# Deferred residual and logit steps in the log-space FFN and the router, and the attention normalisation split over two engines

A Trainium2 kernel in raw Bass, reviewed for correctness before it was run.

## The reference

~~~python
import numpy as np
import jax
import jax.numpy as jnp
def _softmax(x, axis=-1):
    return jax.nn.softmax(x, axis=axis)
def _gelu(x):
    return jax.nn.gelu(x, approximate=True)
def _silu(x):
    return jax.nn.silu(x)
def _sigmoid(x):
    return jax.nn.sigmoid(x)
def _layernorm(x, axis=-1, eps=1e-05):
    m = jnp.mean(x, axis=axis, keepdims=True)
    v = jnp.var(x, axis=axis, keepdims=True)
    return (x - m) / jnp.sqrt(v + eps)
def _scatter_add(tgt, idx, src, axis=0):
    return tgt.at[idx].add(src)
def _segment_sum(src, seg, n):
    return jax.ops.segment_sum(src, seg, n)
kernel_name = 'mk_gnn_ffn_d2_gnn_r32_912afb'
def setup_inputs(seed: int=0):
    np.random.seed(seed)
    _w = jnp.asarray
    def _rec_inputs():
        import jax
        import jax.numpy as jnp
        _gk = jax.random.key(seed)
        x = 0.0009128 + 1.001 * jax.random.normal(jax.random.fold_in(_gk, 1), (3125, 256), jnp.float32)
        src = jax.random.randint(jax.random.fold_in(_gk, 2), (50000,), 0, 3125, jnp.int32)
        dst = jnp.minimum((3125 * jax.random.uniform(jax.random.fold_in(_gk, 3), (50000,)) ** 2.0).astype(jnp.int32), 99999)
        _o = jnp.argsort(dst, stable=True)
        src = src[_o]
        dst = dst[_o]
        edge_attr_3 = -0.000563758 + 1.00031 * jax.random.normal(jax.random.fold_in(_gk, 12), (50000, 3), jnp.float32)
        return (x, src, dst, edge_attr_3)
    x, src, dst, edge_attr_3 = _rec_inputs()
    def _L0_gnn_setup():
        import jax, jax.numpy as jnp
        import numpy as np
        MUL = 64
        N_NODES = 10000
        N_EDGES = 10000
        DIM = MUL + 3 * MUL
        SQ3 = float(np.sqrt(3.0))
        INV_MUL = float(1.0 / np.sqrt(MUL))
        INV_TP = float(1.0 / np.sqrt(2 * MUL))
        def _split(f):
            return (f[:, :MUL], f[:, MUL:].reshape(f.shape[0], MUL, 3))
        def _lin(x0, x1, w0, w1):
            return (x0 @ w0 * INV_MUL, jnp.einsum('eum,uv->evm', x1, w1) * INV_MUL)
        def _fctp(x0, x1, sh1, w00, w11, w01, w10):
            dot = jnp.einsum('eum,em->eu', x1, sh1) / SQ3
            out0 = (x0 @ w00 + dot @ w11) * INV_TP
            out1 = (jnp.einsum('eu,uv->ev', x0, w01)[:, :, None] * sh1[:, None, :] + jnp.einsum('eum,uv->evm', x1, w10)) * INV_TP
            return (out0, out1)
        def _forward(atom_feature, edge_vector, weights, edge_index):
            ls0, ls1, ld0, ld1, t1_00, t1_11, t1_01, t1_10, t2_00, t2_11, t2_01, t2_10, lh0, lh1, lsc = weights
            src, dst = (edge_index[0], edge_index[1])
            r = edge_vector / (jnp.linalg.norm(edge_vector, axis=-1, keepdims=True) + 1e-12)
            sh1 = SQ3 * r
            x0, x1 = _split(atom_feature)
            s0, s1 = _lin(x0[src], x1[src], ls0, ls1)
            d0, d1 = _lin(x0[dst], x1[dst], ld0, ld1)
            h0, h1 = _fctp(s0, s1, sh1, t1_00, t1_11, t1_01, t1_10)
            h0, h1 = _lin(h0, h1, lh0, lh1)
            sc = jax.nn.leaky_relu(h0) @ lsc * INV_MUL
            full = jnp.concatenate([sc, jnp.zeros((sc.shape[0], 3 * MUL), sc.dtype)], axis=-1)
            act = jax.nn.softmax(full, axis=-1)
            o0, o1 = _fctp(h0, h1, sh1, t2_00, t2_11, t2_01, t2_10)
            tp2_flat = jnp.concatenate([o0, o1.reshape(o1.shape[0], 3 * MUL)], axis=-1)
            msgs = act * tp2_flat
            agg = jax.ops.segment_sum(msgs, dst, num_segments=atom_feature.shape[0])
            return atom_feature + agg
        _WNAMES = ['lin_src_w0', 'lin_src_w1', 'lin_dst_w0', 'lin_dst_w1', 'tp1_w00', 'tp1_w11', 'tp1_w01', 'tp1_w10', 'tp2_w00', 'tp2_w11', 'tp2_w01', 'tp2_w10', 'lin_hidden_w0', 'lin_hidden_w1', 'lin_scalar_w']
        key = jax.random.key(seed)
        ks = jax.random.split(key, 18)
        inp = {n: jax.random.normal(ks[i], (MUL, MUL), jnp.float32) for i, n in enumerate(_WNAMES)}
        inp['atom_feature'] = jax.random.normal(ks[15], (N_NODES, DIM), jnp.float32)
        inp['edge_vector'] = jax.random.normal(ks[16], (N_EDGES, 3), jnp.float32)
        inp['edge_index'] = jax.random.randint(ks[17], (2, N_EDGES), 0, N_NODES, dtype=jnp.int32)
        return inp
    _L0_gnn_all = _L0_gnn_setup()
    _L0_gnn_in = {k: v for k, v in _L0_gnn_all.items() if k in ('lin_src_w0', 'lin_src_w1', 'lin_dst_w0', 'lin_dst_w1', 'tp1_w00', 'tp1_w11', 'tp1_w01', 'tp1_w10', 'tp2_w00', 'tp2_w11', 'tp2_w01', 'tp2_w10', 'lin_hidden_w0', 'lin_hidden_w1', 'lin_scalar_w')}
    del _L0_gnn_all
    def _L0_ffn_setup():
        import jax, jax.numpy as jnp
        import numpy as np
        EPS = 1e-08
        key = jax.random.key(seed)
        kx, kw, kb = jax.random.split(key, 3)
        B, S, K, N = (64, 128, 256, 256)
        x = jax.random.normal(kx, (B, S, K), dtype=jnp.float32)
        bound_w = np.sqrt(6.0 / K) / np.sqrt(1.0 + 5.0)
        weight = jax.random.uniform(kw, (N, K), dtype=jnp.float32, minval=-bound_w, maxval=bound_w)
        bound_b = 1.0 / np.sqrt(K)
        bias = jax.random.uniform(kb, (N,), dtype=jnp.float32, minval=-bound_b, maxval=bound_b)
        return {'x': x, 'weight': weight, 'bias': bias}
    _L0_ffn_all = _L0_ffn_setup()
    _L0_ffn_in = {k: v for k, v in _L0_ffn_all.items() if k in ('weight', 'bias')}
    del _L0_ffn_all
    def _L1_gnn_setup():
        import jax, jax.numpy as jnp
        import numpy as np
        N_NODES = 50000
        N_EDGES = 25000
        DIM = 256
        HEADS = 8
        DIM_OUT = 32
        key = jax.random.key(seed)
        ks = jax.random.split(key, 9)
        s = 1.0 / np.sqrt(DIM)
        inner = HEADS * DIM_OUT
        return {'x': jax.random.normal(ks[0], (N_NODES, DIM), dtype=jnp.float32), 'Wq': jax.random.uniform(ks[1], (DIM, inner), jnp.float32, -s, s), 'bq': jax.random.uniform(ks[2], (inner,), jnp.float32, -s, s), 'Wk': jax.random.uniform(ks[3], (DIM, inner), jnp.float32, -s, s), 'bk': jax.random.uniform(ks[4], (inner,), jnp.float32, -s, s), 'Wv': jax.random.uniform(ks[5], (DIM, inner), jnp.float32, -s, s), 'bv': jax.random.uniform(ks[6], (inner,), jnp.float32, -s, s), 'src': jax.random.randint(ks[7], (N_EDGES,), 0, N_NODES), 'dst': jax.random.randint(ks[8], (N_EDGES,), 0, N_NODES)}
    _L1_gnn_all = _L1_gnn_setup()
    _L1_gnn_in = {k: v for k, v in _L1_gnn_all.items() if k in ('Wq', 'bq', 'Wk', 'bk', 'Wv', 'bv')}
    del _L1_gnn_all
    def _L1_ffn_setup():
        import jax, jax.numpy as jnp
        import numpy as np
        E = 8
        K = 2
        D = 256
        H = 512
        DOUT = 256
        EPS = 1e-05
        key = jax.random.key(seed)
        ks = jax.random.split(key, 9)
        s = 0.02
        return {'x': jax.random.normal(ks[0], (4, 256, D), jnp.float32), 'gamma': 1.0 + 0.05 * jax.random.normal(ks[1], (D,), jnp.float32), 'beta': 0.05 * jax.random.normal(ks[2], (D,), jnp.float32), 'Wr': 0.01 * jax.random.normal(ks[3], (D, E), jnp.float32), 'br': jnp.zeros((E,), jnp.float32), 'W1': s * jax.random.normal(ks[4], (E, D, H), jnp.float32), 'b1': s * jax.random.normal(ks[5], (E, H), jnp.float32), 'W2': s * jax.random.normal(ks[6], (E, H, DOUT), jnp.float32), 'b2': s * jax.random.normal(ks[7], (E, DOUT), jnp.float32)}
    _L1_ffn_all = _L1_ffn_setup()
    _L1_ffn_in = {k: v for k, v in _L1_ffn_all.items() if k in ('gamma', 'beta', 'Wr', 'br', 'W1', 'b1', 'W2', 'b2')}
    del _L1_ffn_all
    return {'x': x, 'src': src, 'dst': dst, 'edge_attr_3': edge_attr_3, 'L0_gnn_lin_src_w0': _L0_gnn_in['lin_src_w0'], 'L0_gnn_lin_src_w1': _L0_gnn_in['lin_src_w1'], 'L0_gnn_lin_dst_w0': _L0_gnn_in['lin_dst_w0'], 'L0_gnn_lin_dst_w1': _L0_gnn_in['lin_dst_w1'], 'L0_gnn_tp1_w00': _L0_gnn_in['tp1_w00'], 'L0_gnn_tp1_w11': _L0_gnn_in['tp1_w11'], 'L0_gnn_tp1_w01': _L0_gnn_in['tp1_w01'], 'L0_gnn_tp1_w10': _L0_gnn_in['tp1_w10'], 'L0_gnn_tp2_w00': _L0_gnn_in['tp2_w00'], 'L0_gnn_tp2_w11': _L0_gnn_in['tp2_w11'], 'L0_gnn_tp2_w01': _L0_gnn_in['tp2_w01'], 'L0_gnn_tp2_w10': _L0_gnn_in['tp2_w10'], 'L0_gnn_lin_hidden_w0': _L0_gnn_in['lin_hidden_w0'], 'L0_gnn_lin_hidden_w1': _L0_gnn_in['lin_hidden_w1'], 'L0_gnn_lin_scalar_w': _L0_gnn_in['lin_scalar_w'], 'L0_ffn_weight': _L0_ffn_in['weight'], 'L0_ffn_bias': _L0_ffn_in['bias'], 'L1_gnn_Wq': _L1_gnn_in['Wq'], 'L1_gnn_bq': _L1_gnn_in['bq'], 'L1_gnn_Wk': _L1_gnn_in['Wk'], 'L1_gnn_bk': _L1_gnn_in['bk'], 'L1_gnn_Wv': _L1_gnn_in['Wv'], 'L1_gnn_bv': _L1_gnn_in['bv'], 'L1_ffn_gamma': _L1_ffn_in['gamma'], 'L1_ffn_beta': _L1_ffn_in['beta'], 'L1_ffn_Wr': _L1_ffn_in['Wr'], 'L1_ffn_br': _L1_ffn_in['br'], 'L1_ffn_W1': _L1_ffn_in['W1'], 'L1_ffn_b1': _L1_ffn_in['b1'], 'L1_ffn_W2': _L1_ffn_in['W2'], 'L1_ffn_b2': _L1_ffn_in['b2']}
def reference(x, src, dst, edge_attr_3, L0_gnn_lin_src_w0, L0_gnn_lin_src_w1, L0_gnn_lin_dst_w0, L0_gnn_lin_dst_w1, L0_gnn_tp1_w00, L0_gnn_tp1_w11, L0_gnn_tp1_w01, L0_gnn_tp1_w10, L0_gnn_tp2_w00, L0_gnn_tp2_w11, L0_gnn_tp2_w01, L0_gnn_tp2_w10, L0_gnn_lin_hidden_w0, L0_gnn_lin_hidden_w1, L0_gnn_lin_scalar_w, L0_ffn_weight, L0_ffn_bias, L1_gnn_Wq, L1_gnn_bq, L1_gnn_Wk, L1_gnn_bk, L1_gnn_Wv, L1_gnn_bv, L1_ffn_gamma, L1_ffn_beta, L1_ffn_Wr, L1_ffn_br, L1_ffn_W1, L1_ffn_b1, L1_ffn_W2, L1_ffn_b2):
    import jax
    import jax.numpy as jnp
    def _L0_gnn_ref(atom_feature, edge_vector, lin_src_w0, lin_src_w1, lin_dst_w0, lin_dst_w1, tp1_w00, tp1_w11, tp1_w01, tp1_w10, tp2_w00, tp2_w11, tp2_w01, tp2_w10, lin_hidden_w0, lin_hidden_w1, lin_scalar_w, edge_index):
        import jax, jax.numpy as jnp
        import numpy as np
        MUL = 64
        N_NODES = 10000
        N_EDGES = 10000
        DIM = MUL + 3 * MUL
        SQ3 = float(np.sqrt(3.0))
        INV_MUL = float(1.0 / np.sqrt(MUL))
        INV_TP = float(1.0 / np.sqrt(2 * MUL))
        def _split(f):
            return (f[:, :MUL], f[:, MUL:].reshape(f.shape[0], MUL, 3))
        def _lin(x0, x1, w0, w1):
            return (x0 @ w0 * INV_MUL, jnp.einsum('eum,uv->evm', x1, w1) * INV_MUL)
        def _fctp(x0, x1, sh1, w00, w11, w01, w10):
            dot = jnp.einsum('eum,em->eu', x1, sh1) / SQ3
            out0 = (x0 @ w00 + dot @ w11) * INV_TP
            out1 = (jnp.einsum('eu,uv->ev', x0, w01)[:, :, None] * sh1[:, None, :] + jnp.einsum('eum,uv->evm', x1, w10)) * INV_TP
            return (out0, out1)
        def _forward(atom_feature, edge_vector, weights, edge_index):
            ls0, ls1, ld0, ld1, t1_00, t1_11, t1_01, t1_10, t2_00, t2_11, t2_01, t2_10, lh0, lh1, lsc = weights
            src, dst = (edge_index[0], edge_index[1])
            r = edge_vector / (jnp.linalg.norm(edge_vector, axis=-1, keepdims=True) + 1e-12)
            sh1 = SQ3 * r
            x0, x1 = _split(atom_feature)
            s0, s1 = _lin(x0[src], x1[src], ls0, ls1)
            d0, d1 = _lin(x0[dst], x1[dst], ld0, ld1)
            h0, h1 = _fctp(s0, s1, sh1, t1_00, t1_11, t1_01, t1_10)
            h0, h1 = _lin(h0, h1, lh0, lh1)
            sc = jax.nn.leaky_relu(h0) @ lsc * INV_MUL
            full = jnp.concatenate([sc, jnp.zeros((sc.shape[0], 3 * MUL), sc.dtype)], axis=-1)
            act = jax.nn.softmax(full, axis=-1)
            o0, o1 = _fctp(h0, h1, sh1, t2_00, t2_11, t2_01, t2_10)
            tp2_flat = jnp.concatenate([o0, o1.reshape(o1.shape[0], 3 * MUL)], axis=-1)
            msgs = act * tp2_flat
            agg = jax.ops.segment_sum(msgs, dst, num_segments=atom_feature.shape[0])
            return atom_feature + agg
        _WNAMES = ['lin_src_w0', 'lin_src_w1', 'lin_dst_w0', 'lin_dst_w1', 'tp1_w00', 'tp1_w11', 'tp1_w01', 'tp1_w10', 'tp2_w00', 'tp2_w11', 'tp2_w01', 'tp2_w10', 'lin_hidden_w0', 'lin_hidden_w1', 'lin_scalar_w']
        weights = (lin_src_w0, lin_src_w1, lin_dst_w0, lin_dst_w1, tp1_w00, tp1_w11, tp1_w01, tp1_w10, tp2_w00, tp2_w11, tp2_w01, tp2_w10, lin_hidden_w0, lin_hidden_w1, lin_scalar_w)
        return _forward(atom_feature, edge_vector, weights, edge_index)
    def _L0_ffn_ref(x, weight, bias):
        import jax, jax.numpy as jnp
        import numpy as np
        EPS = 1e-08
        orig_shape = x.shape
        K = weight.shape[1]
        xf = x.reshape(-1, K)
        log_x = jnp.log(jnp.abs(xf) + EPS)
        x_sign = jnp.sign(xf)
        log_w = jnp.log(jnp.abs(weight) + EPS)
        w_sign = jnp.sign(weight)
        mx = jnp.max(log_x, axis=-1, keepdims=True)
        mw = jnp.max(log_w, axis=-1, keepdims=True)
        acc = jnp.einsum('mk,nk->mn', jnp.exp(log_x - mx), jnp.exp(log_w - mw))
        log_out = jnp.log(acc) + mx + mw.T
        out_sign = jnp.sign(jnp.einsum('mk,nk->mn', x_sign, w_sign))
        out = out_sign * jnp.exp(log_out) + bias
        return out.reshape(orig_shape[:-1] + (weight.shape[0],))
    def _L1_gnn_ref(x, Wq, bq, Wk, bk, Wv, bv, src, dst):
        import jax, jax.numpy as jnp
        import numpy as np
        N_NODES = 50000
        N_EDGES = 25000
        DIM = 256
        HEADS = 8
        DIM_OUT = 32
        n = x.shape[0]
        q = (x @ Wq + bq).reshape(n, HEADS, DIM_OUT)
        k = (x @ Wk + bk).reshape(n, HEADS, DIM_OUT)
        v = (x @ Wv + bv).reshape(n, HEADS, DIM_OUT)
        scores = jnp.einsum('ehd,ehd->eh', q[src], k[dst]) / jnp.sqrt(jnp.asarray(DIM_OUT, dtype=x.dtype))
        m = jax.ops.segment_max(scores, dst, num_segments=n)
        m = jnp.where(jnp.isfinite(m), m, 0.0)
        e = jnp.exp(scores - m[dst])
        z = jax.ops.segment_sum(e, dst, num_segments=n)
        p = e / jnp.maximum(z[dst], 1e-16)
        out = jax.ops.segment_sum(v[src] * p[:, :, None], dst, num_segments=n)
        return out.reshape(n, HEADS * DIM_OUT)
    def _L1_ffn_ref(x, gamma, beta, Wr, br, W1, b1, W2, b2):
        import jax, jax.numpy as jnp
        import numpy as np
        E = 8
        K = 2
        D = 256
        H = 512
        DOUT = 256
        EPS = 1e-05
        mu = jnp.mean(x, axis=-1, keepdims=True)
        var = jnp.mean(jnp.square(x - mu), axis=-1, keepdims=True)
        xn = (x - mu) * jax.lax.rsqrt(var + EPS) * gamma + beta
        logits = jnp.einsum('bsd,de->bse', xn, Wr) + br
        top_vals, top_idx = jax.lax.top_k(logits, K)
        w = jax.nn.softmax(top_vals, axis=-1)
        w_full = jnp.einsum('bsk,bske->bse', w, jax.nn.one_hot(top_idx, E, dtype=w.dtype))
        y = jnp.zeros(x.shape[:-1] + (DOUT,), x.dtype)
        for e in range(E):
            h = jax.nn.gelu(jnp.einsum('bsd,dh->bsh', xn, W1[e]) + b1[e], approximate=False)
            y_e = jnp.einsum('bsh,hd->bsd', h, W2[e]) + b2[e]
            y = y + y_e * w_full[..., e, None]
        return y
    edge_index = jnp.stack([src, dst])
    x = x + _L0_gnn_ref(_layernorm(x, axis=-1), edge_attr_3, L0_gnn_lin_src_w0, L0_gnn_lin_src_w1, L0_gnn_lin_dst_w0, L0_gnn_lin_dst_w1, L0_gnn_tp1_w00, L0_gnn_tp1_w11, L0_gnn_tp1_w01, L0_gnn_tp1_w10, L0_gnn_tp2_w00, L0_gnn_tp2_w11, L0_gnn_tp2_w01, L0_gnn_tp2_w10, L0_gnn_lin_hidden_w0, L0_gnn_lin_hidden_w1, L0_gnn_lin_scalar_w, edge_index)
    x = x + _L0_ffn_ref(_layernorm(x, axis=-1)[None], L0_ffn_weight, L0_ffn_bias)[0]
    x = x + _L1_gnn_ref(_layernorm(x, axis=-1), L1_gnn_Wq, L1_gnn_bq, L1_gnn_Wk, L1_gnn_bk, L1_gnn_Wv, L1_gnn_bv, src, dst)
    x = x + _L1_ffn_ref(_layernorm(x, axis=-1)[None], L1_ffn_gamma, L1_ffn_beta, L1_ffn_Wr, L1_ffn_br, L1_ffn_W1, L1_ffn_b1, L1_ffn_W2, L1_ffn_b2)[0]
    return x
_drawn_inputs = setup_inputs
def setup_inputs(seed=0):
    import zlib
    import numpy as np
    out = dict(_drawn_inputs(seed))
    spreads = {'L1_ffn_br': (0.0, 0.8)}
    factors = {'L0_ffn_bias': 8.0,
     'L1_gnn_Wq': 5.858,
     'L1_gnn_bq': 64.0,
     'L1_gnn_Wk': 5.304,
     'L1_gnn_bk': 8.0,
     'L1_gnn_bv': 8.0,
     'L1_ffn_gamma': 8.0,
     'L1_ffn_beta': 8.0,
     'L1_ffn_Wr': 7.856,
     'L1_ffn_W1': 6.876,
     'L1_ffn_b1': 49.732,
     'L1_ffn_W2': 6.697,
     'L1_ffn_b2': 64.0}
    for name, (base, spread) in spreads.items():
        noise = np.random.default_rng([zlib.crc32(name.encode()), seed]).standard_normal(out[name].shape)
        drawn = base * np.exp(spread * noise) if base else spread * noise
        out[name] = jnp.asarray(drawn.astype(out[name].dtype))
    for name, factor in factors.items():
        out[name] = (out[name] * factor).astype(out[name].dtype)
    return out
~~~

## The kernel before

This version passed the check below.

Parts that the change does not touch are left out, as marked.

~~~python
import concourse.bass as bass
from concourse import mybir
from contextlib import ExitStack
F32 = mybir.dt.float32
BF16 = mybir.dt.bfloat16
I32 = mybir.dt.int32
U32 = mybir.dt.uint32
ALU = mybir.AluOpType
ACT = mybir.ActivationFunctionType
AX = mybir.AxisListType
P = 128
NODES = 3125
NT = 25
NPAD = NT * P
D = 256
MUL = 64
EDGES = 50000
ET = 400
EPAD = ET * P
GT = 4
NG = ET // GT
UN = 4
NI = NG // UN
STEPS = ET + NT - 1
SB = -(-STEPS // GT)
UA = 2
QUN = 10
RING = QUN * GT
T0W = 512
HEADS = 8
HD = 32
A = D + HEADS
C = 1.0 / 8.0
TP = 1.0 / 128.0 ** 0.5
SQ3 = 3.0 ** 0.5
BIG = 3.0e38
NE = 8
HID = 512
# ... lines 39 to 59 left out
def is_last(i, n=NT):
    return isinstance(i, int) and i == n - 1
def tile(t, i):
    if isinstance(i, int):
        return t[:, i, :]
# ... lines 65 to 71 left out
class Mem:
# ... lines 73 to 75 left out
    def sb(self, name, shape, dt=F32):
        return self.ctx.enter_context(self.nc.sbuf_tensor(f"{self.tag}_{name}", shape, dt))
    def ps(self, name, shape, dt=F32):
        return self.ctx.enter_context(self.nc.psum_tensor(f"{self.tag}_{name}", shape, dt))
    def sem(self, name):
        self.sems.append(self.nc.alloc_semaphore(name=f"{self.tag}_{name}"))
# ... lines 82 to 86 left out
FW = EPAD // P
SC = 8
SE = EPAD // SC
# ... lines 90 to 123 left out
def sort_edges(nc, d, k, flag):
    with ExitStack() as ctx:
# ... lines 126 to 141 left out
        S = m.sem
        raw_in, keyed, tied, counted, ranked, made, staged, carried, put, back, own = (S(n) for n in (
            "raw_in", "keyed", "tied", "counted", "ranked", "made", "staged", "carried", "put", "back", "own"))
        with nc.Block() as block:
            @block.gpsimd
            def _(e):
                unsorted = e.value_load(flag[0:1, 0:1], min_val=0, max_val=EPAD)
                with e.If(unsorted > 0):
# ... lines 150 to 163 left out
                    def scatter(t):
                        wait(e, put, t * 16)
                        e.wait_ge(carried, 2 * t + 1)
                        e.tensor_tensor(scr[:, 0:1], scr[:, 1:2], scr[:, 1:2], ALU.add).then_inc(carried, 1)
                        e.tensor_copy(row[:, :], tile(rows, t)).then_inc(staged, 1)
                        e.tensor_copy(at[:, :], cols(rank, t, 1)).then_inc(staged, 1)
                        e.wait_ge(staged, 2 * t + 2)
# ... lines 171 to 223 left out
def setup(nc, d, k):
    with ExitStack() as ctx:
# ... lines 226 to 259 left out
        W = {n: w[:, i, :] for i, n in enumerate(names)}
        with nc.Block() as block:
# ... lines 262 to 290 left out
            def _(e):
# ... lines 292 to 312 left out
                for c in range(4):
                    link(e.tensor_scalar(hit[:, :], ends[:, :], step_tile[:, c:c + 1], 0.0, ALU.is_le, ALU.add,
                                         accum_out=tcol[:, c:c + 1]))
                e.tensor_copy(tbc[:, :, :], tcol[:, :].unsqueeze(2).to_broadcast([P, 4, P])).then_inc(walk, 1)
                e.wait_ge(walk_pe, 2)
                link(e.tensor_copy(walk_i[:, :], ps_e[0:1, :]))
# ... lines 319 to 393 left out
def moments(nc, k, tag):
    with ExitStack() as ctx:
# ... lines 396 to 400 left out
        with nc.Block() as block:
            @block.vector
            def _(e):
                def stat(i, j, it):
                    e.bn_stats(tile(stats, i), tile(k["X"], i)).then_inc(st, 1)
                turns(stat, bufs=1, un=5)(e)
                def aggr(i):
                    wait(e, st, NT)
                    e.bn_aggr(tile(k["mv"], i), tile(stats, i)).then_inc(mv, 1)
                for i in range(NT):
                    aggr(i)
                e.wait_ge(mv, NT)
                e.tensor_scalar_add(var[:, :], k["mv"][:, :, 1], 1e-5).then_inc(ve, 1)
                e.wait_ge(sq, 1)
                e.reciprocal(k["rstd"][:, :], root[:, :]).then_inc(ve, 1)
            @block.scalar
            def _(e):
                e.wait_ge(ve, 1)
                e.activation(root[:, :], var[:, :], ACT.Sqrt).then_inc(sq, 1)
def nodes0(nc, d, k):
    with ExitStack() as ctx:
# ... lines 422 to 429 left out
        with nc.Block() as block:
            @block.vector
            def _(e):
                def body(i, j, it):
                    wait(e, stored[j], it * 16)
                    X = tile(k["X"], i)
# ... lines 436 to 500 left out
WALK = "the walk visits each edge tile and each node tile in order, in as many steps as it has"
# ... lines 502 to 523 left out
def edges0(nc, d, k):
    with ExitStack() as ctx:
        m = Mem(nc, ctx, "edges0")
        G = m.sb("G", [P, UN, GT, T0W])
# ... lines 528 to 532 left out
        XT = m.sb("XT", [P, 2, GT * P])
        HT = m.sb("HT", [P, 2, GT * P])
# ... lines 535 to 548 left out
        S = m.sem
# ... lines 550 to 558 left out
        with nc.Block() as block:
            @block.gpsimd
            def _(e):
                def direct(g, b):
# ... lines 563 to 567 left out
                    q = G[:, b, :, 448:512]
                    e.tensor_tensor(q, q, cols(k["s2"], g * GT, GT).unsqueeze(2).to_broadcast([P, GT, 64]), ALU.mult).then_inc(q_ok, 1)
                gathers(e, scr, scr_ok, staged, landed, d["tab0"], lambda b, j: G[:, b, j, :], stage,
                        lambda g: [(uv_ok, g - UN + 1), (o0_ok, g - UN + 1), (xt_ps, g - UN + 1)],
# ... lines 572 to 574 left out
            def _(e):
                e.memset(acc[:, :, :], 0.0).then_inc(acc_ok, 1)
                e.wait_ge(acc_ok, 1)
                def turn(g, b, it):
# ... lines 579 to 592 left out
                def weights(g, between):
                    e.wait_ge(en_ok, g + 1)
                    e.wait_ge(ex_ok, g + 1)
                    wait(e, rz_ok, g)
                    e.scalar_tensor_tensor(z[:, :], en[:, :], 192.0, zs[:, :], ALU.mult, ALU.add).then_inc(z_ok, 1)
                    e.wait_ge(z_ok, g + 1)
                    wait(e, m0_ok, g)
                    e.reciprocal(rz[:, :], z[:, :]).then_inc(rz_ok, 1)
                    e.wait_ge(rz_ok, g + 1)
                    wait(e, uv_ok, g)
                    wait(e, m1_ok, g)
                    e.tensor_tensor(enr[:, :], en[:, :], rz[:, :], ALU.mult).then_inc(enr_ok, 1)
                    between()
                    e.wait_ge(enr_ok, g + 1)
                    e.tensor_tensor(rr[:, :, :], tiles(k["r"], g * GT, GT),
                                    enr[:, :].unsqueeze(2).to_broadcast([P, GT, 3]), ALU.mult).then_inc(rr_ok, 1)
                def slot_of(g):
                    return (g % (RING // GT)) * GT
# ... lines 611 to 615 left out
                def scalar_part(g):
                    e.wait_ge(o0_ok, g + 1)
                    e.wait_ge(w_ok, g + 1)
                    e.tensor_tensor(tiles(ring, slot_of(g), GT)[:, :, 0:64], o0[:, :, :], ex[:, :, :], ALU.mult).then_inc(m0_ok, 1)
                def turned(g):
# ... lines 621 to 623 left out
                    e.tensor_tensor(o1[:, UA:GT, :, :], four(ps_p)[:, UA:GT, 64:128].unsqueeze(2).to_broadcast([P, n, 3, 64]),
                                    rr[:, UA:GT, :].unsqueeze(3).to_broadcast([P, n, 3, 64]), ALU.mult).then_inc(ud_ok, 1)
                def vector_part(g):
                    e.wait_ge(uv_ok, g + 1)
# ... lines 628 to 633 left out
                def add(blk, j, n):
                    e.wait_ge(sum_ps, blk * GT + j + 1)
                    e.wait_ge(acc_ok, blk * GT + j + 1)
                    e.tensor_tensor(place(acc, n, D), place(acc, n, D), ps_a[j][:, 0:D], ALU.add).then_inc(acc_ok, 1)
                def body(it, last=False):
                    for b in range(UN):
# ... lines 640 to 672 left out
            def _(e):
# ... lines 674 to 708 left out
                def body(it, last=False):
                    for b in range(UN):
# ... lines 711 to 714 left out
                        def between(h):
                            if not first:
                                for j in (2 * h, 2 * h + 1):
                                    aggregate(g - 2, b, j, slots[j])
                        if last and b == UN - 1:
                            products(g, b)
                            between(0)
# ... lines 722 to 734 left out
            def _(e):
# ... lines 736 to 744 left out
                def exps(g):
                    e.wait_ge(nm_ok, g + 1)
                    wait(e, m0_ok, g)
                    wait(e, z_ok, g)
                    wait(e, enr_ok, g)
                    for t in range(GT):
# ... lines 751 to 754 left out
                def weighted(g):
                    e.wait_ge(rz_ok, g + 1)
                    for t in range(GT):
                        x = e.activation(ex[:, t, :], ex[:, t, :], ACT.Identity, scale=rz[:, t:t + 1])
                    x.then_inc(w_ok, 1)
                def vectors(g, b):
                    e.wait_ge(enr_ok, g + 1)
# ... lines 762 to 770 left out
                def body(it, last=False):
                    for b in range(UN):
                        g = it * UN + b
                        if not last:
                            stage_sources(e, k, stage, g + UN, b, it + 1, landed, staged)
                        end = last and b == UN - 1
                        if not end:
                            inputs(g + 1, (b + 1) % UN)
# ... lines 779 to 791 left out
def lns(nc, d, k):
    EPS = 1e-8
    with ExitStack() as ctx:
        m = Mem(nc, ctx, "lns")
        w = m.sb("w", [P, 2, D])
        wa = m.sb("wa", [P, 2, D])
        ws = m.sb("ws", [P, 2, D], BF16)
        bias = m.sb("bias", [P, D])
        xn = m.sb("xn", [P, 2, D])
        at = m.sb("at", [P, 2, D])
        ab = m.sb("ab", [P, 2, D])
        wabs = m.sb("wabs", [P, 2, D])
        st = m.sb("st", [P, 2, D], BF16)
        sg = m.sb("sg", [P, 2, D])
        o = m.sb("o", [P, 2, D])
        o2 = m.sb("o2", [P, 2, D])
        ps_t = [m.ps(f"ps_t{i}", [P, 512]) for i in range(2)]
        ps_m = [m.ps(f"ps_m{i}", [P, 512]) for i in range(2)]
        ps_g = [m.ps(f"ps_g{i}", [P, 512]) for i in range(2)]
        S = m.sem
        ab_ok, wabs_ok = S("ab_ok"), S("wabs_ok")
        loaded, wa_ok, ws_ok, xn_ok, t_ps, at_ok, st_ok, y_ps, g_ps, sg_ok, o_ok, o2_ok, x_ok = (S(n) for n in (
            "loaded", "wa_ok", "ws_ok", "xn_ok", "t_ps", "at_ok", "st_ok", "y_ps", "g_ps", "sg_ok", "o_ok", "o2_ok", "x_ok"))
        with nc.Block() as block:
            @block.sync
            def _(e):
                e.dma_start(w[:, :, :], d["lnsT"].rearrange("(c p) n -> p c n", p=P)).then_inc(loaded, 16)
                e.dma_start(bias[:, :], d["lns_b"].to_broadcast([P, D])).then_inc(loaded, 16)
            @block.gpsimd
            def _(e):
                e.wait_ge(loaded, 32)
                e.wait_ge(wabs_ok, 1)
                e.tensor_scalar_add(wa[:, :, :], wabs[:, :, :], EPS).then_inc(wa_ok, 1)
            @block.vector
            def _(e):
                e.wait_ge(loaded, 32)
                def norm(i, j):
                    wait(e, t_ps, i - 1)
                    e.tensor_scalar(xn[:, j, :], tile(k["X"], i), cols(k["mvf"], i * 2, 1), cols(k["rstd"], i, 1),
                                    ALU.subtract, ALU.mult).then_inc(xn_ok, 1)
                def guard(i, j):
                    e.wait_ge(ab_ok, i + 1)
                    wait(e, y_ps, i - 1)
                    e.tensor_scalar_add(at[:, j, :], ab[:, j, :], EPS).then_inc(at_ok, 1)
                def body(i, j, it):
                    if not (isinstance(i, int) and i >= NT - 2):
                        norm(i + 2, j)
                    if not is_last(i):
                        guard(i + 1, 1 - j)
                    e.wait_ge(sg_ok, i + 1)
                    e.wait_ge(y_ps, i + 1)
                    wait(e, o2_ok, i - 1)
                    e.tensor_tensor(o[:, j, :], sg[:, j, :], ps_m[j][:, 0:D], ALU.mult).then_inc(o_ok, 1)
                    e.wait_ge(o_ok, i + 1)
                    wait(e, x_ok, i - 1)
                    e.tensor_tensor(o2[:, j, :], o[:, j, :], bias[:, :], ALU.add).then_inc(o2_ok, 1)
                    e.wait_ge(o2_ok, i + 1)
                    e.tensor_tensor(tile(k["X"], i), tile(k["X"], i), o2[:, j, :], ALU.add).then_inc(x_ok, 1)
                norm(0, 0)
                norm(1, 1)
                guard(0, 0)
                turns(body)(e)
            @block.tensor
            def _(e):
                e.wait_ge(wa_ok, 1)
                e.wait_ge(ws_ok, 1)
                def inputs(i, j):
                    e.wait_ge(xn_ok, i + 1)
                    wait(e, ab_ok, i - 1)
                    wait(e, st_ok, i - 1)
                    for c in range(2):
                        x = e.transpose(ps_t[j][:, c * P:(c + 1) * P], xn[:, j, c * P:(c + 1) * P], k["ident"][:, :])
                    x.then_inc(t_ps, 1)
                def body(i, j, it):
                    if not is_last(i):
                        inputs(i + 1, 1 - j)
                    e.wait_ge(st_ok, i + 1)
                    wait(e, sg_ok, i - 1)
                    for c in range(2):
                        x = e.matmul(ps_g[j][:, 0:D], st[:, j, c * P:(c + 1) * P], ws[:, c, :], start=c == 0, stop=c == 1)
                    x.then_inc(g_ps, 1)
                    e.wait_ge(at_ok, i + 1)
                    wait(e, o_ok, i - 1)
                    for c in range(2):
                        x = e.matmul(ps_m[j][:, 0:D], at[:, j, c * P:(c + 1) * P], wa[:, c, :], start=c == 0, stop=c == 1)
                    x.then_inc(y_ps, 1)
                inputs(0, 0)
                turns(body)(e)
            @block.scalar
            def _(e):
                e.wait_ge(loaded, 32)
                e.activation(wabs[:, :, :], w[:, :, :], ACT.Abs).then_inc(wabs_ok, 1)
                e.activation(ws[:, :, :], w[:, :, :], ACT.Sign).then_inc(ws_ok, 1)
                def inputs(i, j):
                    e.wait_ge(t_ps, i + 1)
                    wait(e, g_ps, i - 1)
                    e.activation(st[:, j, :], ps_t[j][:, 0:D], ACT.Sign).then_inc(st_ok, 1)
                    wait(e, at_ok, i - 1)
                    e.activation(ab[:, j, :], ps_t[j][:, 0:D], ACT.Abs).then_inc(ab_ok, 1)
                def body(i, j, it):
                    if not is_last(i):
                        inputs(i + 1, 1 - j)
                    e.wait_ge(g_ps, i + 1)
                    wait(e, o_ok, i - 1)
                    e.activation(sg[:, j, :], ps_g[j][:, 0:D], ACT.Sign).then_inc(sg_ok, 1)
                inputs(0, 0)
                turns(body)(e)
def qkv(nc, d, k):
    with ExitStack() as ctx:
# ... lines 901 to 908 left out
        S = m.sem
# ... lines 910 to 912 left out
        with nc.Block() as block:
            @block.sync
            def _(e):
                e.dma_start(w[:, :, :], d["wqkv"].rearrange("(c p) n -> p c n", p=P)).then_inc(loaded, 16)
                e.dma_start(bias[:, :], d["bqkv"].to_broadcast([P, 768])).then_inc(loaded, 16)
                def body(i, j, it):
                    e.wait_ge(row_ok, i + 1)
                    for n, name in enumerate(("qtab", "vtab")):
                        t = d[name].rearrange("(n p) c -> n p c", p=P)
                        dst = t[i, :, :] if isinstance(i, int) else t[bass.ds(i, 1), :, :].rearrange("a p c -> (a p) c")
                        e.dma_start(dst, row[:, j, n * D:(n + 1) * D]).then_inc(stored[j], 16)
                turns(body, bufs=4)(e)
                for j in range(4):
                    e.wait_ge(stored[j], 32 * len(range(j, NT, 4)))
            @block.gpsimd
            def _(e):
                e.memset(k["zeros"][:, :], 0.0).then_inc(zero_ok, 1)
                e.wait_ge(zero_ok, 1)
                e.dma_start(d["xg"].rearrange("(n p) c -> p n c", p=P),
                            k["zeros"][:, :].unsqueeze(1).to_broadcast([P, NX, D])).then_inc(k["zeroed"], 16)
            @block.vector
            def _(e):
                def norm(i, j):
                    wait(e, t_ps, i - 1)
                    e.tensor_scalar(xn[:, j, :], tile(k["X"], i), cols(k["mvf"], i * 2, 1), cols(k["rstd"], i, 1),
                                    ALU.subtract, ALU.mult).then_inc(xn_ok, 1)
                def body(i, j, it):
                    if not (isinstance(i, int) and i >= NT - 2):
                        norm(i + 2, j % 2)
                    e.wait_ge(y_ps, i + 1)
                    wait(e, stored[j], it * 32)
                    e.tensor_tensor(row[:, j, 0:D], ps_y[j % 2][:, 0:D], bias[:, 0:D], ALU.add)
                    e.tensor_tensor(tile(k["K"], i)[:, 0:D], ps_y[j % 2][:, D:2 * D], bias[:, D:2 * D], ALU.add)
                    e.tensor_tensor(row[:, j, D:2 * D], ps_y[j % 2][:, 512:768], bias[:, 512:768], ALU.add).then_inc(row_ok, 1)
                e.wait_ge(loaded, 32)
# ... lines 948 to 978 left out
def scores(nc, d, k):
    with ExitStack() as ctx:
        m = Mem(nc, ctx, "scores")
        Q = m.sb("Q", [P, QUN * GT, D])
# ... lines 983 to 1001 left out
        with nc.Block() as block:
# ... lines 1003 to 1007 left out
            def _(e):
# ... lines 1009 to 1012 left out
                def add(blk, i, j, t):
                    e.wait_ge(part_ok, blk + 1)
                    e.wait_ge(s_ok, blk * GT + j + 1)
                    s = cols(k["S"], t, HEADS)
                    e.tensor_tensor(s, s, part[:, i, j * HEADS:(j + 1) * HEADS], ALU.add).then_inc(s_ok, 1)
                def body(blk, b, it):
                    first = isinstance(blk, int) and blk == 0
# ... lines 1020 to 1061 left out
            def _(e):
# ... lines 1063 to 1070 left out
                QA = UN
# ... lines 1072 to 1074 left out
CH = 16
CT = ET // CH
CE = CT * P
def softmax_shift(nc, d, k):
    B = 1.0e38
    with ExitStack() as ctx:
        m = Mem(nc, ctx, "shift")
        ST = m.sb("ST", [P, CE])
        DT = m.sb("DT", [P, CE + 2])
        pen = m.sb("pen", [P, CE + 1])
        eq = m.sb("eq", [P, CE + 1])
        F = m.sb("F", [P, CE])
        R = m.sb("R", [P, CE])
# ... lines 1088 to 1109 left out
        with nc.Block() as block:
            @block.tensor
            def _(e):
# ... lines 1113 to 1123 left out
                e.wait_ge(side, 1)
                e.transpose(ps_e[0:HEADS, 0:P], hsel[:, :], k["ident"][:, :]).then_inc(pe, 1)
                e.wait_ge(side, 2)
                e.wait_ge(chain, 1)
# ... lines 1128 to 1138 left out
            def _(e):
                e.memset(down[:, :], 0.0).then_inc(made, 1)
                e.memset(up[:, :], 0.0).then_inc(made, 1)
                e.wait_ge(made, 2)
                e.tensor_copy(down[:, HEADS:P], k["ident"][:, 0:P - HEADS]).then_inc(made, 1)
                e.tensor_copy(up[:, 0:P - HEADS], k["ident"][:, HEADS:P]).then_inc(made, 1)
                e.iota(pi[:, 0:1], pattern=[[1, 1]], base=0, channel_multiplier=1).then_inc(made, 1)
            @block.scalar
            def _(e):
                e.activation(by4(D2), D4.unsqueeze(3).to_broadcast([P, CT, CH, HEADS]), ACT.Copy).then_inc(ordered, 1)
                for n, (a, j0, w) in enumerate(rounds):
                    to = DT[:, 1 + j0 * P:1 + (j0 + w) * P] if a == 0 else ST[:, j0 * P:(j0 + w) * P]
                    e.wait_ge(tr, n + 1)
                    e.activation(to, ps[n % 2][:, 0:w * P], ACT.Copy).then_inc(ev, 1)
                e.wait_ge(chain, 2)
                e.activation(F[:, :], R[:, :], ACT.Exp, scale=1.0 / HD ** 0.5).then_inc(ex_ok, 1)
                for n, (a, j0, w) in enumerate(rounds[half:]):
                    e.wait_ge(back, n + 1)
                    e.activation(S4[:, j0:j0 + w, :, :],
                                 ps[n % 2][:, 0:w * P].rearrange("p (j c h) -> p j c h", j=w, h=HEADS), ACT.Copy).then_inc(back_ev, 1)
            @block.vector
            def _(e):
# ... lines 1161 to 1170 left out
                link(e.tensor_copy(pf[:, :], pi[:, 1:3]))
                e.tensor_scalar(hsel[:, :], k["iota"][:, 0:HEADS], pf[:, 0:1], None, ALU.is_equal).then_inc(sel, 1)
                e.tensor_scalar(csel[:, :], k["iota"][:, 0:CH], pf[:, 1:2], None, ALU.is_equal).then_inc(sel, 1)
                e.wait_ge(sel, 2)
# ... lines 1175 to 1186 left out
                link(e.tensor_copy(ends[:, 2:3], R[:, 0:1]))
                e.tensor_tensor(spread[:, :, :], ends[:, :].unsqueeze(2).to_broadcast([P, 4, CH]),
                                csel[:, :].unsqueeze(1).to_broadcast([P, 4, CH]), ALU.mult).then_inc(chain, 1)
                e.wait_ge(pe, 2)
                e.tensor_copy(hselT[:, :], ps_e[0:HEADS, 0:P]).then_inc(side, 1)
                e.memset(carry[:, :, :], -B)
                e.wait_ge(pe, 3)
                link(e.tensor_copy(small[:, :, :], ps_e[0:HEADS, 128:192].rearrange("p (a c) -> p a c", a=4)))
                link(e.tensor_tensor_scan(carry[:, 0, 1:CH + 1], small[:, 1, :], small[:, 0, :], -B, ALU.add, ALU.max))
                link(e.tensor_tensor_scan(carry[:, 1, CH - 1::-1], small[:, 3, ::-1], small[:, 2, ::-1], -B, ALU.add, ALU.max))
# ... lines 1197 to 1199 left out
                link(e.tensor_tensor(pick[:, :, :], ps_e[:, 256:288].rearrange("p (a c) -> p a c", a=2),
                                     csel[:, :].unsqueeze(1).to_broadcast([P, 2, CH]), ALU.mult))
                link(e.tensor_reduce(init[:, :], pick[:, :, :], AX.X, ALU.add))
                link(e.tensor_tensor_scan(F[:, :], pen[:, 0:CE], ST[:, :], init[:, 0:1], ALU.add, ALU.max))
# ... lines 1204 to 1206 left out
def aggregate1(nc, d, k):
    with ExitStack() as ctx:
        m = Mem(nc, ctx, "agg1")
        V = m.sb("V", [P, QUN, GT, D])
# ... lines 1211 to 1216 left out
        staged, carried, msg_ok, p_ok, hot_ok, sum_ps, acc_ok = (
            m.sem(n) for n in ("staged", "carried", "msg_ok", "p_ok", "hot_ok", "sum_ps", "acc_ok"))
        acc = k["acc1"]
        with nc.Block() as block:
            @block.gpsimd
            def _(e):
                gathers(e, scr, carried, staged, landed, d["vtab"], lambda b, j: V[:, b, j, :], stage,
                        lambda g: [(msg_ok, g - QUN + 1)], un=QUN)
            @block.vector
            def _(e):
                e.memset(acc[:, :, :], 0.0).then_inc(acc_ok, 1)
                def hots(blk, b):
                    wait(e, sum_ps, blk * GT - GT)
                    one_hots(e, k, hot[:, b % 2, :, :], blk).then_inc(hot_ok, 1)
                def add(blk, j, n):
                    e.wait_ge(sum_ps, blk * GT + j + 1)
                    e.wait_ge(acc_ok, blk * GT + j + 1)
                    e.tensor_tensor(place(acc, n, A), place(acc, n, A), ps_a[j][:, 0:A], ALU.add).then_inc(acc_ok, 1)
                def walk(blk, n):
                    return list(walk_values(nc, e, k, "walk_n", blk, n))
                def body(it):
                    for b in range(QUN):
                        g = it * QUN + b
                        first = isinstance(g, int) and g == 0
                        if b % 2 == 0:
                            to = ([None] * GT + walk(g, 1)) if first else walk(g - 1, 2)
# ... lines 1243 to 1248 left out
                        slot = (g % (RING // GT)) * GT
                        p = cols(k["S"], g * GT * HEADS, GT * HEADS).rearrange("p (t h) -> p t h", h=HEADS)
                        e.tensor_copy(tiles(ring, slot, GT)[:, :, D:A], p).then_inc(p_ok, 1)
                        added(2)
                        e.wait_ge(landed[b], (it + 1) * 16 * GT)
                        e.tensor_tensor(tiles(ring, slot, GT)[:, :, 0:D].rearrange("p t (h c) -> p t h c", c=HD),
                                        V[:, b, :, :].rearrange("p t (h c) -> p t h c", c=HD),
                                        p.unsqueeze(3).to_broadcast([P, GT, HEADS, HD]), ALU.mult).then_inc(msg_ok, 1)
                        added(3)
                rolled(e, NG // QUN, body)
                for blk in range(NG, SB + 1):
                    to = walk_values(nc, e, k, "walk_n", blk - 1)
                    if blk < SB:
                        hots(blk, blk)
                    for j in range(GT):
                        add(blk - 1, j, to[j])
                e.wait_ge(acc_ok, SB * GT + 1)
            @block.scalar
            def _(e):
                def body(it):
                    for b in range(QUN):
                        stage_sources(e, k, stage, it * QUN + b, b, it, landed, staged)
                rolled(e, NG // QUN, body)
            @block.tensor
            def _(e):
                def block_of(blk, b):
                    slots = walk_values(nc, e, k, "walk_slot", blk)
                    for j in range(GT):
                        e.wait_ge(hot_ok, blk + 1)
                        if j == 0 and not (isinstance(blk, int) and blk >= NG):
                            e.wait_ge(msg_ok, blk + 1)
                            e.wait_ge(p_ok, blk + 1)
                        wait(e, acc_ok, blk * GT + j - GT + 2)
                        e.matmul(ps_a[j][:, 0:A], hot[:, b % 2, j, :], place(ring, slots[j], A), start=True, stop=True).then_inc(sum_ps, 1)
                def body(it):
                    for b in range(QUN):
                        block_of(it * QUN + b, b)
                rolled(e, NG // QUN, body)
                for blk in range(NG, SB):
                    block_of(blk, blk)
def add_acc1(nc, k):
    with ExitStack() as ctx:
        m = Mem(nc, ctx, "add1")
        z, rz = m.sb("z", [P, NT, HEADS]), m.sb("rz", [P, NT, HEADS])
        s = m.sem("s")
        acc = k["acc1"]
        with nc.Block() as block:
            @block.vector
            def _(e):
                e.tensor_scalar_max(z[:, :, :], acc[:, :, D:D + HEADS], 1e-16).then_inc(s, 1)
                e.wait_ge(s, 1)
                e.reciprocal(rz[:, :, :], z[:, :, :]).then_inc(s, 1)
                e.wait_ge(s, 2)
                v = acc[:, :, 0:D].rearrange("p n (h c) -> p n h c", c=HD)
                e.tensor_tensor(v, v, rz[:, :, :].unsqueeze(3).to_broadcast([P, NT, HEADS, HD]), ALU.mult).then_inc(s, 1)
                e.wait_ge(s, 3)
                e.tensor_tensor(k["X"][:, :, :], k["X"][:, :, :], acc[:, :, 0:D], ALU.add).then_inc(s, 1)
def route(nc, d, k):
    with ExitStack() as ctx:
        m = Mem(nc, ctx, "route")
        gb = k["gb"]
        wr = m.sb("wr", [P, 2, NE])
        br = m.sb("br", [P, NE])
        xn = m.sb("xn", [P, 2, D])
        xt = m.sb("xt", [P, 2, D])
        lg = m.sb("lg", [P, NT, NE])
        top = m.sb("top", [P, NT, 8])
        idx = m.sb("idx", [P, NT, 8], U32)
        idf = m.sb("idf", [P, NT, 2])
        df, ed, ep = (m.sb(n, [P, NT]) for n in ("df", "ed", "ep"))
        w0, w1 = k["w"][:, 0:NT], k["w"][:, NT:2 * NT]
        one = k["one"]
        ps_t = [m.ps(f"ps_t{i}", [P, 512]) for i in range(2)]
        ps_l = [m.ps(f"ps_l{i}", [P, 512]) for i in range(2)]
        S = m.sem
        loaded, xn_ok, t_ps, xt_ok, xc_ok, l_ps, lg_ok, top_ok, idx_ok, own, df_ok, ed_ok = (S(n) for n in (
            "loaded", "xn_ok", "t_ps", "xt_ok", "xc_ok", "l_ps", "lg_ok", "top_ok", "idx_ok", "own", "df_ok", "ed_ok"))
        with nc.Block() as block:
            @block.sync
            def _(e):
                e.dma_start(gb[:, 0, :], d["gamma"]).then_inc(loaded, 16)
                e.dma_start(gb[:, 1, :], d["beta"]).then_inc(loaded, 16)
                e.dma_start(wr[:, :, :], d["Wr"].rearrange("(c p) n -> p c n", p=P)).then_inc(loaded, 16)
                e.dma_start(br[:, :], d["br"].to_broadcast([P, NE])).then_inc(loaded, 16)
                e.dma_start(k["b1b2"][:, :], d["b1b2"].to_broadcast([P, NE * (HID + D)])).then_inc(k["w_in"], 16)
                e.dma_start(k["W1"][:, :, :, :], d["W1"].rearrange("x (c p) h -> p x c h", p=P)).then_inc(k["w_in"], 16)
                e.dma_start(k["W2"][:, :, :, :], d["W2"].rearrange("x (c p) h -> p x c h", p=P)).then_inc(k["w_in"], 16)
            @block.vector
            def _(e):
                def norm(i, j):
                    wait(e, t_ps, i - 1)
                    wait(e, xc_ok, i - 1)
                    e.tensor_scalar(xn[:, j, :], tile(k["X"], i), cols(k["mvf"], i * 2, 1), cols(k["rstd"], i, 1),
                                    ALU.subtract, ALU.mult).then_inc(xn_ok, 1)
                def body(i, j, it):
                    if not (isinstance(i, int) and i >= NT - 2):
                        norm(i + 2, j)
                    e.wait_ge(t_ps, i + 1)
                    wait(e, l_ps, i - 1)
                    for c in range(2):
                        e.tensor_scalar(xt[:, j, c * P:(c + 1) * P], ps_t[j][:, c * P:(c + 1) * P], gb[:, 0, c:c + 1],
                                        gb[:, 1, c:c + 1], ALU.mult, ALU.add).then_inc(xt_ok, 1)
                    e.wait_ge(l_ps, i + 1)
                    e.tensor_tensor(tile(lg, i), ps_l[j][:, 0:NE], br[:, :], ALU.add).then_inc(lg_ok, 1)
                e.wait_ge(loaded, 64)
                norm(0, 0)
                norm(1, 1)
                turns(body)(e)
                n = [0]
                def link(ins):
                    ins.then_inc(own, 1)
                    n[0] += 1
                    e.wait_ge(own, n[0])
                e.wait_ge(lg_ok, NT)
                for i in range(NT):
                    e.max(top[:, i, :], lg[:, i, :]).then_inc(top_ok, 1)
                for i in range(NT):
                    e.wait_ge(top_ok, i + 1)
                    e.max_index(idx[:, i, :], top[:, i, :], lg[:, i, :]).then_inc(idx_ok, 1)
                e.wait_ge(idx_ok, NT)
                link(e.tensor_copy(idf[:, :, :], idx[:, :, 0:2]))
                e.tensor_tensor(df[:, :], top[:, :, 1], top[:, :, 0], ALU.subtract).then_inc(df_ok, 1)
                e.wait_ge(ed_ok, 1)
                link(e.tensor_scalar_add(ep[:, :], ed[:, :], 1.0))
                link(e.reciprocal(w0, ep[:, :]))
                link(e.tensor_tensor(w1, ed[:, :], w0, ALU.mult))
                for r in range(2):
                    link(e.tensor_tensor(one[:, r, :, :], k["iota"][:, 0:NE].unsqueeze(1).to_broadcast([P, NT, NE]),
                                         idf[:, :, r].unsqueeze(2).to_broadcast([P, NT, NE]), ALU.is_equal))
            @block.tensor
            def _(e):
                e.wait_ge(loaded, 64)
                def inputs(i, j):
                    e.wait_ge(xn_ok, i + 1)
                    wait(e, xt_ok, 2 * i - 2)
                    for c in range(2):
                        x = e.transpose(ps_t[j][:, c * P:(c + 1) * P], xn[:, j, c * P:(c + 1) * P], k["ident"][:, :])
                    x.then_inc(t_ps, 1)
                def body(i, j, it):
                    if not is_last(i):
                        inputs(i + 1, 1 - j)
                    e.wait_ge(xt_ok, 2 * i + 2)
                    wait(e, lg_ok, i - 1)
                    for c in range(2):
                        x = e.matmul(ps_l[j][:, 0:NE], xt[:, j, c * P:(c + 1) * P], wr[:, c, :], start=c == 0, stop=c == 1)
                    x.then_inc(l_ps, 1)
                inputs(0, 0)
                turns(body)(e)
            @block.scalar
            def _(e):
                def body(i, j, it):
                    e.wait_ge(xn_ok, i + 1)
                    e.activation(tile(k["XN"], i), xn[:, j, :], ACT.Copy).then_inc(xc_ok, 1)
                turns(body)(e)
                e.wait_ge(df_ok, 1)
                e.activation(ed[:, :], df[:, :], ACT.Exp).then_inc(ed_ok, 1)
HC = HID // P
NX = 2 * NT + NE - 1
NXT = 64
def dispatch(nc, d, k):
    R = 2 * NT
    with ExitStack() as ctx:
# ... lines 1411 to 1426 left out
        with nc.Block() as block:
            @block.gpsimd
            def _(e):
                e.memset(tri[:, :], 1.0).then_inc(made, 1)
# ... lines 1431 to 1446 left out
            def _(e):
# ... lines 1448 to 1464 left out
                link(e.tensor_tensor(inc[:, :, :], inc[:, :, :], tot[:, :, :], ALU.subtract))
                link(e.scalar_tensor_tensor(inc[:, :, :], base[:, :].unsqueeze(2).to_broadcast([P, NE, R]), float(P), inc[:, :, :],
                                            ALU.mult, ALU.add))
                link(e.tensor_tensor(off[:, :, :], ps[0][:, 0:R * NE].rearrange("p (c x) -> p c x", x=NE),
# ... lines 1469 to 1603 left out
def combine(nc, d, k):
    R, NBUF = 2 * NT, 8
    with ExitStack() as ctx:
        m = Mem(nc, ctx, "comb")
        Y = m.sb("Y", [P, NBUF, D])
        landed = [m.sem(f"landed{i}") for i in range(NBUF)]
        added = m.sem("added")
        with nc.Block() as block:
# ... lines 1612 to 1619 left out
            def _(e):
                for c in range(R):
                    e.wait_ge(landed[c % NBUF], 16 * (c // NBUF + 1))
                    wait(e, added, c - NT + 1)
                    X = k["X"][:, c % NT, :]
# ... lines 1625 to 1706 left out
def kernel(**a):
# ... lines 1708 to 1736 left out
    d = {n: nc.dram_tensor("in_" + n, v.shape, mybir.dt.from_np(v.dtype), kind="ExternalInput").ap()
         for n, v in arrays.items()}
    d["sorted"] = nc.dram_tensor("sorted", (EPAD, 8), I32, kind="Internal").ap()
    d["tab0"] = nc.dram_tensor("tab0", (NPAD, T0W), F32, kind="Internal").ap()
    for n in ("qtab", "vtab"):
        d[n] = nc.dram_tensor(n, (NPAD, D), F32, kind="Internal").ap()
    for n in ("xg", "yg"):
        d[n] = nc.dram_tensor(n, (NX * P, D), F32, kind="Internal").ap()
    d["out"] = nc.dram_tensor("out_x", (NODES, D), F32, kind="ExternalOutput").ap()
# ... lines 1746 to 1748 left out
OPTIONS = {}
~~~

## The change

The change shortens waits on the Vector engine in three stages. In `lns` the add of the finished row onto X, and in `route` the evacuation of the logits from PSUM, are deferred by one trip, so that Vector works on another tile while a result completes. In `add_acc1` the division by the softmax sum and the add onto X are divided: Vector takes the first 17 node tiles and GpSimd the last 8. Both start from the reciprocal that Vector computes.

~~~diff
--- before.py
+++ after.py
@@ -832,8 +832,11 @@
                 def guard(i, j):
                     e.wait_ge(ab_ok, i + 1)
                     wait(e, y_ps, i - 1)
                     e.tensor_scalar_add(at[:, j, :], ab[:, j, :], EPS).then_inc(at_ok, 1)
+                def onto_x(i, j):
+                    e.wait_ge(o2_ok, i + 1)
+                    e.tensor_tensor(tile(k["X"], i), tile(k["X"], i), o2[:, j, :], ALU.add).then_inc(x_ok, 1)
                 def body(i, j, it):
                     if not (isinstance(i, int) and i >= NT - 2):
                         norm(i + 2, j)
                     if not is_last(i):
@@ -841,17 +844,18 @@
                     e.wait_ge(sg_ok, i + 1)
                     e.wait_ge(y_ps, i + 1)
                     wait(e, o2_ok, i - 1)
                     e.tensor_tensor(o[:, j, :], sg[:, j, :], ps_m[j][:, 0:D], ALU.mult).then_inc(o_ok, 1)
+                    if not (isinstance(i, int) and i == 0):
+                        onto_x(i - 1, 1 - j)
                     e.wait_ge(o_ok, i + 1)
                     wait(e, x_ok, i - 1)
                     e.tensor_tensor(o2[:, j, :], o[:, j, :], bias[:, :], ALU.add).then_inc(o2_ok, 1)
-                    e.wait_ge(o2_ok, i + 1)
-                    e.tensor_tensor(tile(k["X"], i), tile(k["X"], i), o2[:, j, :], ALU.add).then_inc(x_ok, 1)
                 norm(0, 0)
                 norm(1, 1)
                 guard(0, 0)
                 turns(body)(e)
+                onto_x(NT - 1, (NT - 1) % 2)
             @block.tensor
             def _(e):
                 e.wait_ge(wa_ok, 1)
                 e.wait_ge(ws_ok, 1)
@@ -1289,21 +1293,27 @@
 def add_acc1(nc, k):
     with ExitStack() as ctx:
         m = Mem(nc, ctx, "add1")
         z, rz = m.sb("z", [P, NT, HEADS]), m.sb("rz", [P, NT, HEADS])
-        s = m.sem("s")
-        acc = k["acc1"]
+        z_ok, rz_ok, v_ok, w_ok = (m.sem(n) for n in ("z_ok", "rz_ok", "v_ok", "w_ok"))
+        X, acc = k["X"], k["acc1"]
+        NV = NT - NT // 3
+        def normal(e, a, b, ok):
+            e.wait_ge(rz_ok, 1)
+            v = acc[:, a:b, 0:D].rearrange("p n (h c) -> p n h c", c=HD)
+            e.tensor_tensor(v, v, rz[:, a:b, :].unsqueeze(3).to_broadcast([P, b - a, HEADS, HD]), ALU.mult).then_inc(ok, 1)
+            e.wait_ge(ok, 1)
+            e.tensor_tensor(X[:, a:b, :], X[:, a:b, :], acc[:, a:b, 0:D], ALU.add)
         with nc.Block() as block:
             @block.vector
             def _(e):
-                e.tensor_scalar_max(z[:, :, :], acc[:, :, D:D + HEADS], 1e-16).then_inc(s, 1)
-                e.wait_ge(s, 1)
-                e.reciprocal(rz[:, :, :], z[:, :, :]).then_inc(s, 1)
-                e.wait_ge(s, 2)
-                v = acc[:, :, 0:D].rearrange("p n (h c) -> p n h c", c=HD)
-                e.tensor_tensor(v, v, rz[:, :, :].unsqueeze(3).to_broadcast([P, NT, HEADS, HD]), ALU.mult).then_inc(s, 1)
-                e.wait_ge(s, 3)
-                e.tensor_tensor(k["X"][:, :, :], k["X"][:, :, :], acc[:, :, 0:D], ALU.add).then_inc(s, 1)
+                e.tensor_scalar_max(z[:, :, :], acc[:, :, D:D + HEADS], 1e-16).then_inc(z_ok, 1)
+                e.wait_ge(z_ok, 1)
+                e.reciprocal(rz[:, :, :], z[:, :, :]).then_inc(rz_ok, 1)
+                normal(e, 0, NV, v_ok)
+            @block.gpsimd
+            def _(e):
+                normal(e, NV, NT, w_ok)
 def route(nc, d, k):
     with ExitStack() as ctx:
         m = Mem(nc, ctx, "route")
         gb = k["gb"]
@@ -1339,22 +1349,26 @@
                     wait(e, t_ps, i - 1)
                     wait(e, xc_ok, i - 1)
                     e.tensor_scalar(xn[:, j, :], tile(k["X"], i), cols(k["mvf"], i * 2, 1), cols(k["rstd"], i, 1),
                                     ALU.subtract, ALU.mult).then_inc(xn_ok, 1)
+                def logits(i, j):
+                    e.wait_ge(l_ps, i + 1)
+                    e.tensor_tensor(tile(lg, i), ps_l[j][:, 0:NE], br[:, :], ALU.add).then_inc(lg_ok, 1)
                 def body(i, j, it):
                     if not (isinstance(i, int) and i >= NT - 2):
                         norm(i + 2, j)
                     e.wait_ge(t_ps, i + 1)
                     wait(e, l_ps, i - 1)
                     for c in range(2):
                         e.tensor_scalar(xt[:, j, c * P:(c + 1) * P], ps_t[j][:, c * P:(c + 1) * P], gb[:, 0, c:c + 1],
                                         gb[:, 1, c:c + 1], ALU.mult, ALU.add).then_inc(xt_ok, 1)
-                    e.wait_ge(l_ps, i + 1)
-                    e.tensor_tensor(tile(lg, i), ps_l[j][:, 0:NE], br[:, :], ALU.add).then_inc(lg_ok, 1)
+                    if not (isinstance(i, int) and i == 0):
+                        logits(i - 1, 1 - j)
                 e.wait_ge(loaded, 64)
                 norm(0, 0)
                 norm(1, 1)
                 turns(body)(e)
+                logits(NT - 1, (NT - 1) % 2)
                 n = [0]
                 def link(ins):
                     ins.then_inc(own, 1)
                     n[0] += 1
~~~

## The check

The check is the build for the chip, then a run in the instruction-level simulator with its race detector on. The run must end, and the outputs must be finite and agree with the reference within bounds. The ways it can end:

A. it passes
B. a data race: two accesses to the same memory (SBUF, PSUM or DRAM) that nothing orders, a PSUM bank conflict among them
C. a semaphore race: a wait that different increments can meet, or an increment or clear that is not ordered with a wait and can change what the wait sees
D. deadlock or hang: instructions wait on each other for ever, whether the build finds the cycle, the simulator stops, or the run times out
E. NaN or inf turns up in an output or on the way
F. wrong values: finite, but they differ from the reference by more than the check allows
G. a read of memory that was never written or still holds another tile's data, or an access out of bounds
H. the build refuses the kernel: no space, an operand or instruction that the hardware rules do not allow, or a check of the builder such as low-precision accumulation
I. the chip stops the program with an error

## The review, before the run

**`lns`, Vector.** Trip i now issues `norm(i+2)`, `guard(i+1)`, the `o` product, `onto_x(i - 1, 1 - j)`, then `o2`.
- o2 read after write: `onto_x(i-1)` waits `o2_ok >= i`, and the i-th increment is o2 of trip i-1, already issued.
- o2 reuse: o2 of trip i overwrites slot j, last read by `onto_x(i-2)`. That is increment i-1 of `x_ok`, exactly what `wait(e, x_ok, i - 1)` asks.
- o reuse: `wait(e, o2_ok, i - 1)` covers o2 of trip i-2, the reader of `o[:, j, :]`.
- X: `onto_x(i-1)` touches tile i-1 and `norm(i+2)` reads tile i+2. `norm(i-1)` was ordered through `xn_ok`, PE, `y_ps` and the wait in trip i-1.
- Count: trips 1..24 do tiles 0..23, and `onto_x(NT - 1, (NT - 1) % 2)` does tile 24 from slot 0. That makes 25 adds, none doubled. No other engine waits on `x_ok`.

**`route`, Vector against PE.** At trip i Vector writes xt(i), then runs `logits(i-1)`, which waits `l_ps >= i`.
- Progress: matmul(i-1) needs `xt_ok >= 2i` (issued in trip i-1) and `lg_ok >= i-2` (logits(i-3), issued in trip i-2). PE's transpose of tile i needs `xn_ok >= i+1` and `xt_ok >= 2i-2`, both already issued. There is no cycle.
- ps_l reuse: matmul(i) writes `ps_l[j]` after `lg_ok >= i-1`, which is logits(i-2), the last reader of that bank. While logits(i-1) reads `ps_l[1-j]`, PE can only be in `ps_l[j]` or `ps_t`. Each tensor is [P, 512] fp32, a full 2 KiB bank, so there is no bank collision.
- xt reuse: `wait(e, l_ps, i - 1)` covers matmul(i-2). This wait now carries weight, and its count is right.
- ps_t reuse: the transpose of i+1 waits `xt_ok >= 2i`, both halves of tile i-1.
- Tail: `logits(24, 0)` runs before `e.wait_ge(lg_ok, NT)`, so the count reaches 25.

**First trip.** Both stages skip the deferred step only if i is the int 0. If `turns` rolled trip 0 into a register loop, the deferred step would index tile -1. `turns` is not shown. The passing body of `aggregate1` uses the same test for `rolled`, where `walk(g - 1, 2)` would otherwise index -1. The existing `wait(e, o2_ok, i - 1)` also fits a peeled start. `1 - j` is the established two-slot convention.

**`add_acc1`.** NV = 25 - 8 = 17. Vector owns tiles 0..16 of acc and X, GpSimd tiles 17..24; the ranges are disjoint.
- rz is written once. Both engines wait `rz_ok >= 1`, and only one increment exists.
- Vector's read of acc columns 256..263 for z finishes before `z_ok`, hence before rz. Those columns are not overwritten.
- Each engine's in-place product is followed by a wait on its own semaphore (`v_ok`, `w_ok`) before the add. For GpSimd this also meets the Trainium skill's rule in "GPSIMD Engine Reference" that consecutive Pool instructions are no barrier; each core stays on its own partitions anyway.
- All operands are SBUF fp32, so the ban on GpSimd touching PSUM does not apply. The pattern has three free dims, as Vector's did. `edges0` already runs a broadcast multiply on GpSimd. Sharing the port pair with Vector costs time only.
- Arithmetic per element is unchanged.

**Least trusted place.** The final X add in `normal` carries no increment, so the next block's read of X on Vector depends on the block end waiting for GpSimd. Existing code relies on the block end in the same way. The old last X add had an increment that nobody awaited.

Chances: A 0.88, B 0.04, C 0.01, D 0.015, E 0.005, F 0.01, G 0.015, H 0.02, I 0.005.

Forecast: A.

## The result

The version passed the check.

## Which parts matter

Each of these was run through the same check:

- the change without its part at lines 845 to 849 (from `e.wait_ge(o_ok, i + 1)`) of the kernel before: failed with a data race ("RaceCondition: Single-core race (core 0) / READ(k_X) without proper synchronization with prior op WRITE(k_X) which is DVE instruction #2019, but this READ is only synchronized with DVE instructions through #2018. / Prior Instruction I-5418 : DVE TensorTensor wait:S[lns_o2_ok]>=25 out=[dt.float32@k_X_set+6144:[[6400, 128], [1, 256]]] in=[dt.float32@k_X_set+6144:[[6400, 128], [1, 256]], dt.float32@lns_o2_set:[[512, 128], [1, 256]]] op=AluOpType.add  update:S[lns_x_ok]++1")
- the change without its part at lines 1293 to 1305 (from `s = m.sem("s")`) of the kernel before: passed the check

## Why

**The `lns` deferral.** Trip i adds tile i-1 onto X by `onto_x(i - 1, 1 - j)`, and the call after `turns(body)(e)` adds tile 24.

- o2 is read after `e.wait_ge(o2_ok, i + 1)` inside `onto_x`; called for tile i-1, that asks for i increments, the last from the o2 add of trip i-1.
- Trip i overwrites o2 slot j, last read by `onto_x(i-2)` in trip i-1. That add is increment i-1 of `x_ok`, and `wait(e, x_ok, i - 1)` asks for it.
- Trips 1 to 24 add tiles 0 to 23 and the tail adds tile 24: 25 adds, each tile once.

**What the first left-out run shows.** Without the part at lines 845 to 849, the old inline add stays in the body while the new tail call stays too. Tile 24 is then added twice.

The report fits this. The prior write has offset 6144 = 24 × 256, so it is tile 24, and its `wait:S[lns_o2_ok]>=25` is i + 1 for i = 24: the inline add of the last trip. The tail call waits for `o2_ok` 25 as well, which the o2 add already gave, and never waits on `x_ok`. Its read of X is therefore not ordered behind the inline add ("only synchronized with DVE instructions through #2018").

The report does not name the reader; the tail call is inferred from this count. Tile 24 would also receive o2 twice, but no values from that run are shown.

So the body and the tail must change together. The run does not test the order of the deferred adds themselves.

**A nearby slip.** With a deferral of three trips in `lns`, the add that `wait(e, x_ok, i - 1)` asks for would stand behind that wait in Vector's own queue, and Vector would hang (not run).

**`route`.** `logits(i-1)` waits for l_ps ≥ i, which matmul(i-1) gives. Matmul(i) goes to the other `ps_l` bank after `wait(e, lg_ok, i - 1)`, that is, after logits(i-2). Reading `ps_l[j]` instead of `ps_l[1 - j]` would set Vector's read against matmul(i) in one bank (not run). The tail call brings `lg_ok` to 25 before `e.wait_ge(lg_ok, NT)`.

**`add_acc1`.** NV = 17, so Vector owns tiles 0..16 and GpSimd 17..24. Both wait for the single increment of `rz_ok`, and each waits for its own product before adding. A common counter for both products would let one engine's increment meet the other's wait (not run). With this part left out the check passed as well, so nothing else depends on the split.

**Not settled.** No run isolates `route`. The bodies of `turns` and of the block end are left out. The pass shows only that the simulator accepted the first-trip guards and the final X adds that carry no increment.

## On a chip

The pass leaves open whether, on a chip, the block end waits for GpSimd's last add onto X to land, since that add carries no increment; nothing shown describes that mechanism. It says nothing of the gain either: the Trainium skill's "SBUF — State Buffer" says that a Vector instruction with two SBUF inputs and a GpSimd instruction that reads SBUF block each other, so the two halves of `normal` may partly run one after the other.

## The review in hindsight

The forecast of A was right. The step that decided it was the count in `lns`: "That makes 25 adds, none doubled", together with o2 read and reuse tied to `o2_ok` and `x_ok`. The left-out run fails exactly where that count breaks: tile 24 is added in the body and again in the tail.

At least one statement is wrong. On `wait(e, l_ps, i - 1)` in `route` the review says "This wait now carries weight". It does not. In trip i-1, `logits(i-2)` already executes `e.wait_ge(l_ps, i - 1)` on the same engine, so the wait in trip i is met before it is reached; at trip 2, for example, `logits(0)` in trip 1 has already asked for l_ps ≥ 1. The xt slot is safe, but the ordering comes from `logits` of the trip before. The conclusion is unaffected.

The least trusted place, the X add in `normal` without an increment, was fairly chosen, and the pass shows that the simulator accepts it. The chance for a race was kept low for reasons that, apart from that statement, hold.

## What to carry to other kernels

When a step of a loop is deferred by one trip, count over all trips that the body and the tail together treat each tile exactly once; the left-out run shows that an old step in the body beside a new tail is reported as a race on the last tile. Recount every wait whose producer moved, and ask whether its increment is still issued before the wait on the same engine. Between a write and a later read of one buffer on Vector, program order is not enough: the Trainium skill's "VectorE: DVE Perf Modes" says that the drain between instructions does not make a same-engine read after write safe, and the race detector flagged just such a pair.
